# A change to a kernel

A Trainium2 kernel in Tile for eight cores. Each change is traced through the code before it is run; then its result is given, and at the end why.

## The inputs

From the reference program:

~~~python
kernel_name = 'mk_adj_resnorm_d2_adj_r2_e45fdf'
~~~

The reference program's inputs, by name, type and shape, before any split over the cores:

~~~text
x: bfloat16 [64, 128, 128]
adj: bfloat16 [64, 128, 128]
L0_gnn_widths: bfloat16 [20]
L0_gnn_offsets: bfloat16 [20]
L0_gnn_w_in2f: bfloat16 [128, 128]
L0_gnn_fw1: bfloat16 [20, 128]
L0_gnn_fb1: bfloat16 [128]
L0_gnn_fw2: bfloat16 [128, 128]
L0_gnn_fb2: bfloat16 [128]
L0_gnn_ow1: bfloat16 [128, 128]
L0_gnn_ob1: bfloat16 [128]
L0_gnn_ow2: bfloat16 [128, 128]
L0_gnn_ob2: bfloat16 [128]
L1_gnn_W: bfloat16 [128, 128]
L1_gnn_b: bfloat16 [128]
~~~

## The kernel

This version passes the check below. Parts that the changes do not touch are left out, as marked.

~~~python
import math
import concourse.bass as bass
import concourse.tile as tile
from concourse import mybir
from concourse.replica_groups import PhysicalAddress, get_dma_mask_from_physical, logical_to_physical_core_id
F32 = mybir.dt.float32
BF16 = mybir.dt.bfloat16
I16 = mybir.dt.int16
I32 = mybir.dt.int32
ACT = mybir.ActivationFunctionType
ALU = mybir.AluOpType
P = 128
B = 8
NS = 7
NO = 16
R = 20
LOG2 = math.log(2.0)
SQ = math.sqrt(math.pi) / 2
EPS = 1e-5
MAGIC = 1.5 * 2.0**23
CORES = [list(range(8))]
NC_ = 4
PE, AC, DV, PO = "pe", "act", "dve", "pool"
SLOTS = {"a": 1, "h": 2, "w": 2, "t": 4, "q": 1, "S": 3, "Z": 3}
HOP = {PE: 196, AC: 174, DV: 160, PO: 80}
class Plan:
    def __init__(self):
        self.ops, self.writers, self.tiles, self.rows, self.held = [], {}, {}, {}, {}
    def op(self, eng, cost, reads, writes, fn, tile=None, at=0, bias=0, row=None):
# ... lines 30 to 33 left out
        deps = [w for r in reads for w in self.writers.get(r, ())]
        deps += [w for r in writes for w in self.writers.get(r, ())]
        self.ops.append(dict(eng=eng, cost=cost, deps=sorted(set(deps)), fn=fn, at=at, tile=tile, bias=bias, prev=prev, keys=list(reads) + list(writes)))
# ... lines 37 to 40 left out
    def order(self):
        ops = self.ops
# ... lines 43 to 99 left out
def kernel(tc, ins, outs):
# ... lines 101 to 104 left out
    with tc.sbuf_pool(name="const", bufs=1) as cp, \
         tc.sbuf_pool(name="work", bufs=1) as wp, \
         tc.psum_pool(name="psum", bufs=1) as pp:
        def sb(name, shape, dt=BF16):
            return cp.tile(shape, dt, name=name)
# ... lines 110 to 112 left out
        prm = sb("prm", [R, P + 2])
        sp.dma_start(out=A[:, 0:4, :], in_=adj[:, 0:4, :])
        act.dma_start(out=A[:, 4:8, :], in_=adj[:, 4:8, :])
        sp.dma_start(out=prm[:, 0:P], in_=ins["L0_gnn_fw1"])
        sp.dma_start(out=prm[:, P:P + 1], in_=ins["L0_gnn_widths"].unsqueeze(1))
        sp.dma_start(out=prm[:, P + 1:P + 2], in_=ins["L0_gnn_offsets"].unsqueeze(1))
# ... lines 119 to 127 left out
        sp.dma_start(out=fb1[:], in_=ins["L0_gnn_fb1"].unsqueeze(1))
        sp.dma_start(out=fw2[:], in_=ins["L0_gnn_fw2"])
        sp.dma_start(out=rows[:, 0, :], in_=ins["L0_gnn_fb2"].unsqueeze(0))
        sp.dma_start(out=ow1[:], in_=ins["L0_gnn_ow1"])
        sp.dma_start(out=ob1[:], in_=ins["L0_gnn_ob1"].unsqueeze(1))
        sp.dma_start(out=ow2[:], in_=ins["L0_gnn_ow2"])
        sp.dma_start(out=rows[:, 1, :], in_=ins["L0_gnn_ob2"].unsqueeze(0))
        sp.dma_start(out=Wn[:], in_=ins["L1_gnn_W"])
        sp.dma_start(out=rows[:, 2, :], in_=ins["L1_gnn_b"].unsqueeze(0))
        ones = sb("ones", [P, P])
        avg = sb("avg", [P, P])
        ident = sb("ident", [P, P])
        halfpi = sb("halfpi", [P, 1], F32)
        zc = sb("zc", [P, 1], F32)
        epsc = sb("epsc", [P, 1], F32)
        mhalf = sb("mhalf", [P, 2], F32)
        nl = sb("nl", [P, 2, P])
# ... lines 145 to 151 stand in the diff
        KHI = K32[:].bitcast(BF16).rearrange("p (n t) -> p n t", t=2)
        c128 = sb("c128", [P, B, NS], I16)
        iotaS = sb("iotaS", [P, P, NS])
        tri = sb("tri", [P, P])
# ... lines 156 to 160 left out
        scl = sb("scl", [120, 1], F32)
        nbias = sb("nbias", [120, 1], F32)
        fw1_bd = sb("fw1_bd", [120, 6, P])
        AT = sb("AT", [P, B, P])
        ATf = AT[:].rearrange("p b i -> p (b i)")
# ... lines 166 to 169 left out
        dx = sb("dx", [P, 10, R, 6])
        sn = sb("sn", [P, 56], F32)
        YR = sb("YR", [P, B, 2, P])
        XT = sb("XT", [P, B, P])
        FT = sb("FT", [120, 10, P])
        fb1f = sb("fb1f", [P, 1], F32)
# ... lines 176 to 179 left out
        S0 = sb("S0", [P, 1])
        FB = sb("FB", [P, B, P])
        neg = sb("neg", [P, B, P])
        negc = sb("negc", [P, 1], F32)
# ... lines 184 to 194 stand in the diff
        OH = sb("OH", [P, B, P, NS])
        CW = sb("CW", [P, P])
        YC = sb("YC", [P, B, P])
        M = sb("M", [P, B, P])
# ... lines 199 to 209 left out
        ovc = sb("ovc", [P, 5], F32)
        ovb = sb("ovb", [P, 4])
        jrow = sb("jrow", [P, P], I16)
        OHJ = sb("OHJ", [P, B, P])
        ZO = sb("ZO", [P, P])
# ... lines 215 to 226 stand in the diff
        brow = sb("brow", [P, 2, P])
        rn = sb("rn", [P, B], F32)
        crow = sb("crow", [P, P])
        orow = sb("orow", [P, P])
        N = 2 * P
        EV = [sb(f"EV{c}", [P, 8, N]) for c in range(NC_)]
        AG = sb("AG", [P, NC_, N])
        ZW = sb("ZW", [P, P])
        ZT = sb("ZT", [P, P])
        T = {}
        pl = Plan()
        half = [pp.tile([P, 512], F32, name=f"half{k}") for k in range(2)]
        def ps(key, tag, shape=None, dt=F32):
# ... lines 240 to 245 left out
            T[key] = pp.tile(list(shape), dt, name=key.replace(".", "_"), tag=tag, bufs=SLOTS[tag])
            return T[key]
        def work(key, tag, shape, dt=BF16, bufs=4):
            T[key] = wp.tile(list(shape), dt, name=key.replace(".", "_"), tag=tag, bufs=SLOTS.get(tag, bufs))
# ... lines 250 to 252 left out
        def add(eng, cost, reads, writes, tile=None, at=0, bias=0, row=None):
            def deco(fn):
                pl.op(eng, cost, reads, writes, fn, tile, at, bias, row)
                return fn
            return deco
        def warm(t, n):
            for k in range(n):
                pe.matmul(t[:], lhsT=ones[:], rhs=ones[:].unsqueeze(1).to_broadcast([P, 4, P]), start=True, stop=True)
        for key, cost, fn in (
            ("ones", 141, lambda: dve.memset(ones[:], 1.0)),
            ("sel0", 385, lambda: dve.memset(sel6[:], 0.0)),
# ... lines 264 to 270 stand in the diff
            ("d80", 39, lambda: dve.memset(d8[:], 0.0)),
            ("FB", 335, lambda: dve.memset(FB[:], 0.0)),
            ("dr0", 39, lambda: dve.memset(dr[:], 0.0)),
        ):
            pl.op(DV, cost, [], [key], fn, bias=1e6 if key == "ones" else 0 if key in ("FB", "dr0") else 20000)
        for key, cost, fn in (
            ("ident", 238, lambda: pool.affine_select(out=ident[:], in_=ones[:], pattern=[[-1, P]], compare_op=ALU.is_equal,
# ... lines 278 to 286 left out
            ("tri", 238, lambda: pool.affine_select(out=tri[:], in_=ones[:], pattern=[[1, P]], compare_op=ALU.is_gt,
# ... lines 288 to 290 left out
            ("fb1f", 124, lambda: pool.tensor_copy(out=fb1f[:], in_=fb1[:])),
# ... lines 292 to 294 left out
        ):
            b = {"ident": 1e6, "K16": 9e5, "c128": 8e5, "iotaS": 7e5}.get(key, 0)
            pl.op(PO, cost, ["ones"], [key], fn, at={"fb1f": 6500, "ob1f": 9000}.get(key, 450), bias=b)
        @add(AC, 1283, [], ["sinld"], bias=1e6)
        def _():
            act.preload_act_table(ACT.Sin)
            act.dma_start(out=X[:], in_=ins["x"].rearrange("b i c -> i b c"))
        @add(DV, 131, ["ident"], ["selR"], bias=30000)
        def _():
            dve.tensor_copy(out=selR[:], in_=ident[0:R, 0:R].unsqueeze(2).to_broadcast([R, R, 6]))
        @add(DV, 131, ["ident", "sel0"], ["sel6"], bias=30000)
        def _():
            dve.tensor_copy(
                out=sel6[:].rearrange("p (a b) -> p a b", b=121)[:, :, 0:120].rearrange("p a (r u) -> p a r u", u=6)[:, :, :, 0],
                in_=ident[0:R, 0:R].unsqueeze(1).to_broadcast([R, 6, R]))
        ps("psw", "q")
        for h in range(2):
            @add(PE, 428 if h else 428 + 5 * 427, ["ident"] + (["psT"] if h else []), ["psT", f"psT{h}"], at=3600 if h else 650,
                 tile=("w", "psT") if h == 0 else None, bias=1e6)
            def _(h=h):
                if h == 0:
                    ps("psT", "w", (P, B, P), BF16)
                    warm(T["psw"], 5)
                for b in range(4 * h, 4 * h + 4):
                    pe.transpose(T["psT"][:, b, :], A[:, b, :], ident[:])
            @add(AC, 478, [f"psT{h}", "psT"], [f"AT{h}"], bias=1e6)
            def _(h=h):
                act.copy(out=AT[:, 4 * h:4 * h + 4, :], in_=T["psT"][:, 4 * h:4 * h + 4, :])
        for k in range(2):
            @add(PE, 330, ["sel6"], [f"psBD{k}"], at=4000, tile=("h", f"psBD{k}"))
            def _(k=k):
                t = ps(f"psBD{k}", "h")
                for u in range(3 * k, 3 * k + 3):
                    pe.matmul(t[0:120, (u % 3) * P:(u % 3 + 1) * P], lhsT=sel6[:, u * 120:(u + 1) * 120],
                              rhs=prm[:, 0:P], start=True, stop=True)
            @add(DV, 465, [f"psBD{k}"], [f"fw1{k}"])
            def _(k=k):
                dve.tensor_copy(out=fw1_bd[:, 3 * k:3 * k + 3, :].rearrange("p u g -> p (u g)"), in_=T[f"psBD{k}"][0:120, 0:3 * P])
        @add(PE, 350, ["AT0", "AT1", "selR", "ident"], ["psM"], at=5500, tile=("t", "psM"))
        def _():
            t = ps("psM", "t")
# ... lines 336 to 357 stand in the diff
                sl = slice(512 * h, 512 * h + 512)
                dve.scalar_tensor_tensor(out=KHI[:, sl, 1], in0=ATf[:, sl], scalar=5.0, in1=ATf[:, sl],
                                         op0=ALU.is_lt, op1=ALU.mult)
            @add(DV, 808, [f"K32{h}"], [f"K8{h}"])
            def _(h=h):
                for b in range(4 * h, 4 * h + 4):
                    dve.max(out=K8[:, b, :], in_=K32[:, b * P:(b + 1) * P])
        @add(DV, 98, ["K80", "K81", "d80"], ["d8"])
        def _():
            dve.tensor_scalar(out=d8[:, 0:56].rearrange("p (b s) -> p b s", s=NS), in0=K8h[:, :, 0:NS, 1], scalar1=0.0,
                              scalar2=None, op0=ALU.max)
        @add(DV, 381, ["d8"], ["dx"])
        def _():
            dve.tensor_copy(out=dx[:], in_=d8[:].rearrange("p (g u) -> p g u", u=6).unsqueeze(2).to_broadcast([P, 10, R, 6]))
        @add(AC, 1040, ["AT0", "AT1", "sinld", "halfpi"], ["SR"])
        def _():
            act.activation(YR[:, :, 1, :], AT[:], ACT.Sin, bias=halfpi[:], scale=-math.pi / 10)
        @add(AC, 233 + 1283, ["d8", "SR"], ["sn", "derf"], bias=1000)
        def _():
            act.activation(sn[:], d8[:, 0:56], ACT.Sin, bias=halfpi[:], scale=-math.pi / 10)
            act.preload_act_table(ACT.Derivative_Erf)
        for g, (g0, g1) in enumerate(((0, 4), (4, 8), (8, 10))):
            @add(PE, mm(128 * (g1 - g0)) + (427 * 3 if g == 0 else 0), ["dx", "ident"], [f"psD{g}"], tile=("h", f"psD{g}"))
            def _(g=g, g0=g0, g1=g1):
                t = ps(f"psD{g}", "h")
                if g == 0:
                    warm(t, 1)
                for q in range(g0, g1):
                    pe.matmul(t[0:120, (q - g0) * P:(q - g0 + 1) * P], lhsT=dx[:, q, :, :].rearrange("p r u -> p (r u)"),
                              rhs=ident[:], start=True, stop=True)
            @add(AC, 365 if g == 2 else 700, [f"psD{g}", "scl", "derf"], [f"FT{g}"] + ([] if g < 2 else []))
            def _(g=g, g0=g0, g1=g1):
                act.activation(FT[:, g0:g1, :].rearrange("p g n -> p (g n)"), T[f"psD{g}"][0:120, 0:(g1 - g0) * P],
                               ACT.Derivative_Erf, bias=nbias[:], scale=scl[:])
        @add(AC, 1283, ["FT0", "FT1", "FT2"], ["spld"])
        def _():
            act.preload_act_table(ACT.Softplus)
        @add(PE, 860, ["ident"], ["psX"], at=5500, tile=("w", "psX"))
        def _():
            t = ps("psX", "w", (P, B, P), BF16)
            for b in range(B):
                pe.transpose(t[:, b, :], X[:, b, :], ident[:])
        @add(AC, 904, ["psX"], ["XT"])
        def _():
            act.copy(out=XT[:], in_=T["psX"][:])
        for h in range(2):
            @add(PE, 428, ["XT"], [f"psY{h}"], at=6000, tile=("aw"[h], f"psY{h}"))
            def _(h=h):
                t = ps(f"psY{h}", "aw"[h])
                for b in range(4):
                    pe.matmul(t[:, b * P:(b + 1) * P], lhsT=XT[:, 4 * h + b, :], rhs=w_in[:], start=True, stop=True)
            @add(DV, 602, [f"psY{h}"], [f"Y{h}"])
            def _(h=h):
                dve.tensor_copy(out=YR[:, 4 * h:4 * h + 4, 0, :], in_=T[f"psY{h}"][:].rearrange("p (b f) -> p b f", f=P))
        @add(DV, 185, ["K80", "K81", "c128"], ["idx2"])
        def _():
            dve.tensor_tensor(out=idx2[:], in0=K8l[:, :, 0:NS, 0].unsqueeze(2).to_broadcast([P, B, 2, NS]),
                              in1=c128[:].unsqueeze(2).to_broadcast([P, B, 2, NS]), op=ALU.subtract)
# ... lines 416 to 424 left out
            def _(b=b):
                pool.tensor_tensor(out=YW[:, b, :, :], in0=YR[:, b, 0:1, :].to_broadcast([P, NS, P]),
                                   in1=w2[:, b, 0, :].unsqueeze(2).to_broadcast([P, NS, P]), op=ALU.mult)
# ... lines 428 to 433 left out
        for key, t, w, row, at in (("crow", crow, fw2, 0, 7500), ("orow", orow, ow2, 1, 9500)):
            @add(PE, 330, ["nl0", "nl1", "ones"], ["ps" + key], at=at, tile=("t", "ps" + key))
            def _(key=key, w=w, row=row):
                psC = ps("ps" + key, "t")
# ... lines 438 to 440 left out
            @add(AC, 158, ["ps" + key], [key + "h"])
            def _(key=key, t=t):
                act.copy(out=t[:], in_=T["ps" + key][:, 0:P])
            @add(DV, 202, [key + "h", "ps" + key], [key])
            def _(key=key, t=t):
                dve.tensor_tensor(out=t[64:128, :], in0=T["ps" + key][64:128, 0:P], in1=t[64:128, :], op=ALU.subtract)
        @add(PE, 60, ["fw10", "FT2"], ["psZ"], tile=("t", "psZ"))
        def _():
            pe.matmul(ps("psZ", "t")[:, 0:1], lhsT=fw1_bd[:, 2, :], rhs=FT[:, 9, 0:1], start=True, stop=True)
        @add(AC, 145, ["psZ", "spld", "fb1f"], ["S0"])
        def _():
            act.activation(S0[:], T["psZ"][:, 0:1], ACT.Softplus, bias=fb1f[:], scale=SQ)
        @add(PE, 115, ["S0", "crow", "avg"], ["psZ2"], tile=("t", "psZ2"))
        def _():
            t = ps("psZ2", "t")
            pe.matmul(t[:, 0:P], lhsT=avg[:], rhs=crow[:], start=True, stop=False)
            pe.matmul(t[:, 0:P], lhsT=S0[:, 0:1].to_broadcast([P, P]), rhs=fw2[:], start=False, stop=True)
        @add(AC, 158, ["psZ2"], ["CW"])
        def _():
            act.copy(out=CW[:], in_=T["psZ2"][:, 0:P])
        @add(DV, 602, ["CW", "Y0", "Y1"], ["YC"])
        def _():
            dve.tensor_tensor(out=YC[:], in0=YR[:, :, 0, :], in1=CW[:].unsqueeze(1).to_broadcast([P, B, P]), op=ALU.mult)
        @add(DV, 335, ["AT0", "AT1"], ["M"])
        def _():
            dve.tensor_scalar(out=M[:], in0=AT[:], scalar1=0.0, scalar2=None, op0=ALU.is_equal)
        span = [(u // 2, (0, 4) if u % 2 == 0 else (4, NS)) for u in range(2 * B)]
        for u, (b, (s0, s1)) in enumerate(span):
# ... lines 469 to 471 left out
            @add(PE, mm(n * P), ["fw10", "fw11"] + [f"FT{min(q // 24, 2)}" for q in qs], [f"pH{u}"], tile=("h", f"pH{u}"), row="pH")
            def _(u=u, qs=qs):
                t = ps(f"pH{u}", "h")
                for k, q in enumerate(qs):
                    pe.matmul(t[:, k * P:(k + 1) * P], lhsT=fw1_bd[:, q % 6, :], rhs=FT[:, q // 6, :], start=True, stop=True)
            @add(AC, 145 + 106 * n, [f"pH{u}", "fb1f", "spld"], [f"S{u}"], tile=("S", f"S{u}"), row="S")
            def _(u=u, n=n):
                t = work(f"S{u}", "S", [P, 512])
                act.activation(t[:, 0:n * P], T[f"pH{u}"][:, 0:n * P], ACT.Softplus, bias=fb1f[:], scale=SQ)
            @add(PE, mm(2 * n * P), [f"S{u}", "crow", "avg"], [f"pW{u}"], tile=("w", f"pW{u}"), row="pW")
            def _(u=u, n=n):
                t = ps(f"pW{u}", "w")
                pe.matmul(t[:, 0:n * P], lhsT=avg[:], rhs=crow[:].unsqueeze(1).to_broadcast([P, n, P]), start=True, stop=False)
# ... lines 485 to 491 stand in the diff
                                  in1=YW[:, b, s0:s1, :], op=ALU.mult)
            @add(PE, mm(n * P) + (115 if u % 4 == 3 else 0), [f"Z{u}", f"OH{b}"] + (["YC", "M"] if u % 4 == 3 else []), [f"psA{c}"],
                 tile=("a", f"psA{c}") if u % 4 == 0 else None, row="psA")
            def _(u=u, b=b, c=c, k=k, n=n, s0=s0):
                if u % 4 == 0:
                    ps(f"psA{c}", "a")
                t = T[f"psA{c}"]
                for s in range(n):
                    pe.matmul(t[:, k * P:(k + 1) * P], lhsT=T[f"Z{u}"][:, s, :], rhs=OH[:, b, :, s0 + s],
                              start=(u % 4 == 0 and s == 0), stop=False)
                if u % 4 == 3:
                    for kk in range(2):
                        pe.matmul(t[:, kk * P:(kk + 1) * P], lhsT=YC[:, 2 * c + kk, :], rhs=M[:, 2 * c + kk, :], start=False,
                                  stop=(kk == 1))
            if u % 4 == 3:
                @add(AC, 264, [f"psA{c}", "nf"], [f"AG{c}"])
                def _(c=c):
                    act.activation(AG[:, c, :], T[f"psA{c}"][:, 0:N], ACT.Copy, scale=nf[:])
        for b in range(B):
            @add(DV, 263, [f"K8{b // 4}"], ["KO"])
            def _(b=b):
                dve.scalar_tensor_tensor(out=KO[:, b, :], in0=K32[:, b * P:(b + 1) * P], scalar=K8[:, b, 7:8],
                                         in1=K32[:, b * P:(b + 1) * P], op0=ALU.is_lt, op1=ALU.mult)
        for d in range(len(pl.ops) - B, len(pl.ops)):
            pl.ops[d]["deps"] = [x for x in pl.ops[d]["deps"] if x < len(pl.ops) - B]
        @add(DV, 77, ["K80", "K81"], ["O8a"])
        def _():
            dve.max(out=O8[:, 0:8], in_=K8[:, :, 7])
        @add(DV, 1135, ["KO"], ["O8b"])
        def _():
            dve.max(out=O8[:, 8:16], in_=KO[:].rearrange("p b i -> p (b i)"))
        for k, o8 in enumerate(("O8a", "O8b")):
            @add(DV, 77, [o8], [f"ov{k}"])
            def _(k=k):
                dve.tensor_scalar(out=ov[:, 8 * k:8 * k + 8], in0=OHI[:, 8 * k:8 * k + 8, 1], scalar1=0.0, scalar2=0.0,
                                  op0=ALU.is_gt, op1=ALU.add, accum_out=cnt[:, k:k + 1])
        @add(DV, 70, ["ov0", "ov1"], ["cntb"])
        def _():
            dve.tensor_copy(out=cntb[:], in_=cnt[:])
        @add(DV, 77, ["ov0", "ov1"], ["big0"])
        def _():
            dve.tensor_scalar(out=big[:].rearrange("p k s -> p (k s)"), in0=ov[:], scalar1=-1000.0, scalar2=1000.0,
                              op0=ALU.mult, op1=ALU.add)
# ... lines 535 to 546 stand in the diff
        @add(PE, 60, ["cntb", "ffb", "ones"], ["psFl"], tile=("t", "psFl"))
        def _():
            t = ps("psFl", "t")
            for k, v in enumerate((cntb[:, 0:1], cntb[:, 1:2], ffb[:])):
                pe.matmul(t[:, 0:1], lhsT=ones[:], rhs=v, start=(k == 0), stop=(k == 2))
        @add(DV, 77, ["psFl"], ["nf"])
        def _():
            dve.tensor_scalar(out=nf[:], in0=T["psFl"][:, 0:1], scalar1=-1.0, scalar2=None, op0=ALU.is_lt)
        @add(DV, 77, ["psFl"], ["flag"])
        def _():
            dve.tensor_scalar(out=flag[:], in0=T["psFl"][:, 0:1], scalar1=-1.0, scalar2=None, op0=ALU.is_gt)
        def dense():
# ... lines 559 to 600 stand in the diff
            pe.matmul(psS[:, 0:1], lhsT=tri[:], rhs=cntb[:, 0:1], start=True, stop=False)
            pe.matmul(psS[:, 0:1], lhsT=tri[:], rhs=cntb[:, 1:2], start=False, stop=False)
            pe.matmul(psS[:, 1:2], lhsT=tri[:], rhs=cntb[:, 0:1], start=False, stop=False)
            pe.matmul(psS[:, 1:2], lhsT=tri[:], rhs=cntb[:, 1:2], start=False, stop=False)
            pe.matmul(psS[:, 1:2], lhsT=ident[:], rhs=cntb[:, 0:1], start=False, stop=True)
        @add(DV, 85, ["psS", "big"], ["posb"])
        def _():
            dve.tensor_tensor(out=posb[:].rearrange("p (k s) -> p k s", s=8),
                              in0=T["psS"][:, 0:2].unsqueeze(2).to_broadcast([P, 2, 8]), in1=big[:], op=ALU.add)
        @add(DV, 1135, ["posb", "iotaO"], ["PS"])
        def _():
            dve.tensor_tensor(out=PS[:], in0=iotaO[:], in1=posb[:].unsqueeze(1).to_broadcast([P, P, NO]), op=ALU.is_equal)
        @add(DV, 77, ["O8a", "O8b"], ["cb"])
        def _():
            dve.tensor_single_scalar(out=cb[:], in_=O16[:, :, 0], scalar=896, op=ALU.bitwise_and)
        @add(DV, 77, ["O8a", "O8b"], ["vals0"])
        def _():
            dve.tensor_copy(out=vals[:, :, 0], in_=OHI[:, :, 1])
        @add(DV, 77, ["cb"], ["vals2"])
        def _():
            dve.tensor_copy(out=vals[:, :, 2], in_=cb[:])
        @add(DV, 85, ["cb"], ["vals1"])
        def _():
            dve.tensor_tensor(out=vals[:, :, 1], in0=O16[:, :, 0], in1=cb[:], op=ALU.subtract)
        @add(PE, 920, ["PS", "vals0", "vals1", "vals2", "vals3"], ["psV"], tile=("t", "psV"))
        def _():
            t = ps("psV", "t")
            for s in range(NO):
                pe.matmul(t[:, 0:4], lhsT=PS[:, :, s], rhs=vals[:, s, :], start=(s == 0), stop=(s == NO - 1))
        @add(DV, 69, ["psV"], ["ovc"])
        def _():
            dve.tensor_copy(out=ovc[:, 0:4], in_=T["psV"][:, 0:4])
# ... lines 633 to 651 stand in the diff
            pe.matmul(t[:, 0:P], lhsT=ovb[:, 2:3].to_broadcast([P, P]), rhs=ident[:], start=True, stop=False)
            pe.matmul(t[:, 0:P], lhsT=ovb[:, 3:4].to_broadcast([P, P]), rhs=ident[:], start=False, stop=True)
        @add(DV, 198, ["psJ"], ["jrow"])
        def _():
            dve.tensor_copy(out=jrow[:], in_=T["psJ"][:, 0:P])
        @add(DV, 602, ["jrow", "jcolx"], ["OHJ"])
        def _():
            dve.tensor_tensor(out=OHJ[:], in0=jcolx[:], in1=jrow[:].unsqueeze(1).to_broadcast([P, B, P]), op=ALU.is_equal)
        @add(PE, 900, ["OHJ", "Y0", "Y1", "SR"], ["psG"], tile=("t", "psG"))
        def _():
            t = ps("psG", "t")
            for b in range(B):
                pe.matmul(t[:, 0:2 * P], lhsT=OHJ[:, b, :], rhs=YR[:, b, :, :].rearrange("p t f -> p (t f)"),
                          start=(b == 0), stop=(b == B - 1))
        @add(AC, 158, ["psG"], ["YG"])
        def _():
            act.copy(out=YG[:], in_=T["psG"][:, 0:P])
        @add(DV, 263, ["psG", "iota", "ovc"], ["wov0"])
        def _():
            dve.scalar_tensor_tensor(out=sg[:], in0=iota[:, 0:P], scalar=ovc[:, 1:2], in1=T["psG"][:, P:2 * P],
                                     op0=ALU.is_equal, op1=ALU.mult, accum_out=wov[:])
        @add(DV, 70, ["wov0"], ["wov"])
        def _():
            dve.tensor_tensor(out=wov[:], in0=wov[:], in1=wov[:], op=ALU.mult)
# ... lines 676 to 693 stand in the diff
            pe.matmul(t[:, 0:P], lhsT=avg[:], rhs=crow[:], start=True, stop=False)
            pe.matmul(t[:, 0:P], lhsT=So[:], rhs=fw2[:], start=False, stop=True)
        @add(DV, 202, ["pWo", "YG"], ["ZO"])
        def _():
            dve.tensor_tensor(out=ZO[:], in0=T["pWo"][:, 0:P], in1=YG[:], op=ALU.mult)
        @add(PE, 60, ["ZO"], ["psZT"], tile=("t", "psZT"))
        def _():
            pe.transpose(ps("psZT", "t", (P, P), BF16), ZO[:], ident[:])
        @add(AC, 158, ["psZT"], ["ZT"])
        def _():
            act.copy(out=ZT[:], in_=T["psZT"])
        @add(PE, 60, ["ZT"], ["psZW"], at=9500, tile=("t", "psZW"))
        def _():
            pe.matmul(ps("psZW", "t")[:, 0:P], lhsT=ZT[:], rhs=ow1[:], start=True, stop=True)
        @add(AC, 158, ["psZW", "nf"], ["ZW"])
        def _():
            act.activation(ZW[:], T["psZW"][:, 0:P], ACT.Copy, scale=nf[:])
        @add(PO, 1849, ["rn", "ident"], ["DG"])
        def _():
            pool.tensor_tensor(out=DG[:], in0=ident[:].unsqueeze(1).to_broadcast([P, B, P]),
                               in1=rn[:].unsqueeze(2).to_broadcast([P, B, P]), op=ALU.mult)
        for h in range(4):
            @add(PE, mm(256), ["DG"], [f"psN{h}"], tile=("t", f"psN{h}"))
            def _(h=h):
                t = ps(f"psN{h}", "t")
                for b in range(2):
                    pe.matmul(t[:, b * P:(b + 1) * P], lhsT=A[:, 2 * h + b, :], rhs=DG[:, 2 * h + b, :], start=True, stop=True)
            @add(AC, 264, [f"psN{h}"], [f"AN{h}"])
            def _(h=h):
                act.copy(out=AN[:, 2 * h:2 * h + 2, :].rearrange("p b f -> p (b f)"), in_=T[f"psN{h}"])
        @add(PE, 120, ["ident", "ones"], ["psWT"], at=11000, tile=("t", "psWT"))
        def _():
            pe.transpose(ps("psWT", "t", (P, P), BF16), Wn[:], ident[:])
        @add(AC, 316, ["psWT"], ["WT2"])
        def _():
            act.copy(out=WT2[:, 0, :], in_=T["psWT"])
            act.activation(WT2[:, 1, :], T["psWT"], ACT.Copy, scale=0.01)
        @add(PE, 60, ["ones"], ["psB"], at=11000, tile=("t", "psB"))
        def _():
            pe.matmul(ps("psB", "t")[:, 0:P], lhsT=ones[0:1, :], rhs=rows[:, 2, :], start=True, stop=True)
        @add(AC, 316, ["psB"], ["brow"])
        def _():
            act.activation(brow[:, 0, :], T["psB"][:, 0:P], ACT.Copy, scale=0.5)
            act.activation(brow[:, 1, :], T["psB"][:, 0:P], ACT.Copy, scale=0.005)
# ... lines 738 to 758 left out
                def _():
                    rs = work(key + ".rs", "rs", [P, 2], F32)
                    act.activation(rs[:], T[key + ".mv"][:, :, 1], ACT.Sqrt, bias=epsc[:], scale=1.0)
# ... lines 762 to 781 left out
        for c in range(NC_):
# ... lines 783 to 791 left out
            def _(c=c):
                t = work(f"S2.{c}", "S2", [P, N])
                act.activation(t[:], T[f"ps2.{c}"][:, 0:N], ACT.Softplus, bias=ob1f[:], scale=1.0)
# ... lines 795 to 807 left out
            @add(PE, mm(N), [f"X1.{c}", f"AN{c}"], [f"psG1.{c}"], tile=(tg, f"psG1.{c}"))
            def _(c=c, lo=lo, tg=tg):
                t = ps(f"psG1.{c}", tg)
                for b in range(2):
                    pe.matmul(t[:, b * P:(b + 1) * P], lhsT=T[f"X1.{c}"][:, b, :], rhs=AN[:, lo + b, :], start=True, stop=True)
            @add(AC, 264, [f"psG1.{c}"], [f"G1.{c}"])
            def _(c=c):
                act.copy(out=work(f"G1.{c}", "G1", [P, N])[:], in_=T[f"psG1.{c}"][:, 0:N])
            @add(PE, 3 * mm(N), [f"G1.{c}", "WT2", "brow", "avg"], [f"psO.{c}", f"psOd.{c}"], tile=(tg, f"psO.{c}"))
            def _(c=c, tg=tg):
                t = ps(f"psO.{c}", tg)
                pe.matmul(t[:, 0:N], lhsT=avg[:], rhs=brow[:, 0:1, :].to_broadcast([P, 2, P]), start=True, stop=False)
# ... lines 820 to 823 left out
            @add(AC, 264, [f"psO.{c}"], [f"U.{c}"])
            def _(c=c):
                act.activation(work(f"U.{c}", "U", [P, N])[:], T[f"psO.{c}"][:, 0:N], ACT.Relu, scale=0.99)
            @add(PE, 5 * mm(N), [f"G1.{c}", f"X1.{c}", "WT2", "brow", "avg", f"psOd.{c}"], [f"psQ.{c}"], tile=("qhwa"[c], f"psQ.{c}"))
            def _(c=c, tw=tw):
                t = ps(f"psQ.{c}", "qhwa"[c])
                pe.matmul(t[:, 0:N], lhsT=avg[:], rhs=brow[:, 1:2, :].to_broadcast([P, 2, P]), start=True, stop=False)
                for b in range(2):
                    for q in range(2):
                        pe.matmul(t[64 * b:64 * b + 64, q * P:(q + 1) * P], lhsT=ident[:, q:P:2], rhs=T[f"X1.{c}"][:, b, :],
# ... lines 834 to 838 left out
            @add(PE, mm(N), [f"U.{c}", "ident"], [f"psQ.{c}"])
            def _(c=c):
                pe.matmul(T[f"psQ.{c}"][:, 0:N], lhsT=ident[:], rhs=T[f"U.{c}"][:], start=False, stop=True)
            def src2(c=c):
                return [T[f"psQ.{c}"][:, q * P:(q + 1) * P] for q in range(2)]
            def dst2(c=c):
                return EV[c][:, 0, :].rearrange("p (t f) -> p t f", f=P)
            norm(f"psQ.{c}", src2, dst2, False)
            apply(f"psQ.{c}", f"OUT.{c}", src2, dst2, c)
            @add(PO, 100, [f"OUT.{c}"], [f"EV.{c}"], row="EV")
            def _(c=c):
                send(c)
        EN = mybir.EngineType
        ov_ = out.rearrange("(r c b) (h t) f -> c (b h) r (t f)", c=NC_, b=2, t=2)
        cc = None
        def send(c):
            for arm in tc.SwitchCoreId([EN.Pool, EN.SP]):
                rank = arm.logical % 8
                node = dict(node_id=arm.node_id_4)
# ... lines 858 to 863 left out
                else:
                    cc.wait_entry_barrier(synchronizes=[EV[c][:, 1:8, :]])
                    cc.wait_inc(cc.sems[c], sum(m.bit_count() for m in masks[1:]), acquire=[EV[c][:, 1:8, :]])
# ... lines 867 to 876 stand in the diff
~~~

## The check

Each version is built for the chip and then run in the instruction-level simulator with its race detector on. The run must end, and the outputs must be finite and agree with the reference within bounds. A version can fail by a data race, a semaphore race, a deadlock, NaN or inf, wrong values, a read of memory that it has not written, or a refusal by the build. The simulator fills memory that was never written with NaN and refuses most reads of bytes that still belong to an earlier tile. Tile gives a tile its slot at its first write; tiles of one tag take their slots in the order in which the code first writes them, while other ready work may be reordered; a deadlock over slots is found when the kernel is built.

## Change 1, to the kernel above

~~~diff
--- before.py
+++ after.py
@@ -145,7 +145,6 @@
         sel6 = sb("sel6", [R, 6 * 121])
         selR = sb("selR", [R, R, 6])
         d8 = sb("d8", [P, 60])
-        einv = sb("einv", [P, R], F32)
         hi = float(-0.69140625)
         K32 = sb("K32", [P, B * P], F32)
         K16 = K32[:].bitcast(I16).rearrange("p (n t) -> p n t", t=2)
@@ -184,11 +183,12 @@
         ffb = sb("ffb", [P, 1])
         nf = sb("nf", [P, 1], F32)
         flag = sb("flag", [P, 1], I32)
-        dr = sb("dr", [P, 66])
-        dxr = sb("dxr", [P, 11, R, 6])
-        FTr = sb("FTr", [120, 11, P])
-        wr = sb("wr", [P, 64], F32)
-        kr = sb("kr", [P, 64], F32)
+        dr = sb("dr", [P, 6])
+        dxr = sb("dxr", [P, R, 6])
+        yr = sb("yr", [P, P])
+        FTr = sb("FTr", [120, P])
+        wr = sb("wr", [P, 4], F32)
+        kr = sb("kr", [P, 4], F32)
         Sr = sb("Sr", [P, 512])
         Zr = sb("Zr", [P, 4, P])
         YW = sb("YW", [P, B, NS, P])
@@ -215,12 +215,9 @@
         OHI2 = sb("OHI2", [P, B * P])
         wov = sb("wov", [P, 1], F32)
         sg = sb("sg", [P, P])
-        dxo = sb("dxo", [P, R], F32)
-        FOT = sb("FOT", [P, R])
-        FO = sb("FO", [R, P])
+        FO = sb("FO", [120, P])
         So = sb("So", [P, P])
         YG = sb("YG", [P, P])
-        ro = sb("ro", [P, 2, R], F32)
         AN = sb("AN", [P, B, P])
         DG = sb("DG", [P, B, P])
         WT2 = sb("WT2", [P, 2, P])
@@ -264,7 +261,6 @@
             ("halfpi", 8, lambda: dve.memset(halfpi[:], math.pi / 2)),
             ("epsc", 8, lambda: dve.memset(epsc[:], EPS)),
             ("mhalf", 9, lambda: dve.memset(mhalf[:], -0.5)),
-            ("einv", 28, lambda: dve.memset(einv[:], math.exp(-1.0))),
             ("nl0", 141, lambda: dve.memset(nl[:, 0, :], hi)),
             ("nl1", 141, lambda: dve.memset(nl[:, 1, :], -LOG2 - hi)),
             ("avg", 141, lambda: dve.memset(avg[:], 1.0 / 64)),
@@ -336,22 +332,16 @@
             for b in range(B):
                 pe.matmul(t[:, b:b + 1], lhsT=AT[:, b, :], rhs=ones[:, 0:1], start=True, stop=True)
             pe.matmul(t[0:120, 8:10], lhsT=selR[:].rearrange("p r u -> p (r u)"), rhs=prm[:, P:P + 2], start=True, stop=True)
-            for k in range(2):
-                pe.matmul(t[:, 10 + k * R:10 + (k + 1) * R], lhsT=prm[:, P + k:P + k + 1].to_broadcast([R, P]),
-                          rhs=ident[0:R, 0:R], start=True, stop=True)
         @add(DV, 460, ["psM"], ["scl"])
         def _():
             t = T["psM"]
             dve.reciprocal(scl[:], t[0:120, 8:9])
             dve.tensor_scalar(out=scl[:], in0=scl[:], scalar1=math.sqrt(0.5), scalar2=None, op0=ALU.mult)
             dve.scalar_tensor_tensor(out=nbias[:], in0=t[0:120, 9:10], scalar=-1.0, in1=scl[:], op0=ALU.mult, op1=ALU.mult)
-        @add(DV, 500, ["psM"], ["ro", "rn"])
+        @add(DV, 80, ["psM"], ["rn"])
         def _():
             t = T["psM"]
-            dve.reciprocal(ro[:, 0, :], t[:, 10:10 + R])
             dve.reciprocal(rn[:], t[:, 0:B])
-            dve.tensor_copy(out=ro[:, 1, :], in_=t[:, 10 + R:10 + 2 * R])
-            dve.tensor_scalar(out=ro[:, 0, :], in0=ro[:, 0, :], scalar1=math.sqrt(0.5), scalar2=None, op0=ALU.mult)
         for h in range(2):
             @add(DV, 602, [f"AT{h}", "K16"], [f"K32{h}"])
             def _(h=h):
@@ -485,7 +475,7 @@
                 for s in range(n):
                     pe.matmul(t[:, s * P:(s + 1) * P], lhsT=T[f"S{u}"][:, s * P:(s + 1) * P], rhs=fw2[:], start=False,
                               stop=(s == n - 1))
-            @add(DV, 69 + 134 * n, [f"pW{u}", f"YW{b}"], [f"Z{u}"], tile=("Z", f"Z{u}"), row="Z")
+            @add(DV, 69 + 134 * n, [f"pW{u}", f"YW{b}"] + (["flag", "nf", "FB", "dr0"] if u == 2 else []), [f"Z{u}"], tile=("Z", f"Z{u}"), row="Z")
             def _(u=u, b=b, n=n, s0=s0, s1=s1):
                 t = work(f"Z{u}", "Z", [P, 4, P])
                 dve.tensor_tensor(out=t[:, 0:n, :], in0=T[f"pW{u}"][:, 0:n * P].rearrange("p (s f) -> p s f", f=P),
@@ -535,12 +525,17 @@
         @add(DV, 85, ["big0", "iota8"], ["big"])
         def _():
             dve.tensor_tensor(out=big[:], in0=big[:], in1=iota8[:], op=ALU.add)
-        @add(DV, 335, ["AT0", "AT1"], ["negc"])
-        def _():
-            dve.tensor_scalar(out=neg[:], in0=AT[:], scalar1=0.0, scalar2=0.0, op0=ALU.is_lt, op1=ALU.add, accum_out=negc[:])
-        @add(DV, 77, ["negc"], ["negm"])
-        def _():
-            dve.tensor_scalar(out=negc[:], in0=negc[:], scalar1=0.5, scalar2=1024.0, op0=ALU.is_gt, op1=ALU.mult)
+        @add(PO, 4090, ["AT0", "AT1"], ["negc"], bias=8000)
+        def _():
+            pool.tensor_scalar(out=neg[:], in0=AT[:], scalar1=0.0, scalar2=0.0, op0=ALU.is_lt, op1=ALU.add)
+        @add(PE, 400, ["negc", "ones"], ["psNg"], tile=("t", "psNg"))
+        def _():
+            t = ps("psNg", "t")
+            for b in range(B):
+                pe.matmul(t[:, 0:1], lhsT=neg[:, b, :], rhs=ones[:, 0:1], start=(b == 0), stop=(b == B - 1))
+        @add(DV, 77, ["psNg"], ["negm"])
+        def _():
+            dve.tensor_scalar(out=negc[:], in0=T["psNg"][:, 0:1], scalar1=0.5, scalar2=1024.0, op0=ALU.is_gt, op1=ALU.mult)
         @add(DV, 77, ["negm", "ov1"], ["ffb"])
         def _():
             dve.scalar_tensor_tensor(out=ffb[:], in0=ov[:, 15:16], scalar=1024.0, in1=negc[:], op0=ALU.mult, op1=ALU.add)
@@ -559,42 +554,36 @@
             q = T["psw"]
             rv = nc.values_load(flag[0:1, 0:1], min_val=0, max_val=1)
             with tc.If(rv != 0):
-                with tc.For_i(0, 16, 1) as r:
-                    dve.tensor_copy(out=dr[:, 0:64].rearrange("p (b s) -> p b s", s=8), in_=AT[:, :, bass.ds(r * 8, 8)])
-                    dve.tensor_copy(out=dxr[:], in_=dr[:].rearrange("p (g u) -> p g u", u=6).unsqueeze(2).to_broadcast([P, 11, R, 6]))
-                    dve.tensor_scalar(out=kr[:], in0=dr[:, 0:64], scalar1=0.1, scalar2=MAGIC, op0=ALU.mult, op1=ALU.add)
-                    dve.tensor_scalar(out=kr[:], in0=kr[:], scalar1=MAGIC, scalar2=None, op0=ALU.subtract)
-                    dve.scalar_tensor_tensor(out=wr[:], in0=kr[:], scalar=-10.0, in1=dr[:, 0:64], op0=ALU.mult, op1=ALU.add)
-                    dve.tensor_scalar(out=wr[:], in0=wr[:], scalar1=-5.0, scalar2=5.0, op0=ALU.max, op1=ALU.min)
-                    dve.tensor_scalar(out=kr[:], in0=wr[:], scalar1=-1.0, scalar2=None, op0=ALU.mult)
-                    dve.tensor_tensor(out=wr[:], in0=wr[:], in1=kr[:], op=ALU.max)
-                    act.preload_act_table(ACT.Sin)
-                    act.activation(wr[:], wr[:], ACT.Sin, bias=halfpi[:], scale=-math.pi / 10)
-                    dve.scalar_tensor_tensor(out=kr[:], in0=dr[:, 0:64], scalar=5.0, in1=wr[:], op0=ALU.is_lt, op1=ALU.mult)
-                    dve.tensor_tensor(out=wr[:], in0=kr[:], in1=wr[:], op=ALU.mult)
-                    act.preload_act_table(ACT.Derivative_Erf)
-                    for g in range(0, 11, 4):
-                        n = min(4, 11 - g)
-                        for k in range(n):
-                            pe.matmul(q[0:120, k * P:(k + 1) * P], lhsT=dxr[:, g + k, :, :].rearrange("p r u -> p (r u)"),
-                                      rhs=ident[:], start=True, stop=True)
-                        act.activation(FTr[:, g:g + n, :].rearrange("p g n -> p (g n)"), q[0:120, 0:n * P], ACT.Derivative_Erf,
-                                       bias=nbias[:], scale=scl[:])
-                    act.preload_act_table(ACT.Softplus)
-                    for g in range(16):
+                with tc.For_i(0, B, 1) as b:
+                    with tc.For_i(0, P, 4) as i:
+                        dve.tensor_copy(out=dr[:, 0:4].unsqueeze(1), in_=AT[:, bass.ds(b, 1), bass.ds(i, 4)])
+                        dve.tensor_copy(out=yr[:].unsqueeze(1), in_=YR[:, bass.ds(b, 1), 0, :])
+                        dve.tensor_copy(out=dxr[:], in_=dr[:].unsqueeze(1).to_broadcast([P, R, 6]))
+                        dve.tensor_scalar(out=kr[:], in0=dr[:, 0:4], scalar1=0.1, scalar2=MAGIC, op0=ALU.mult, op1=ALU.add)
+                        dve.tensor_scalar(out=kr[:], in0=kr[:], scalar1=MAGIC, scalar2=None, op0=ALU.subtract)
+                        dve.scalar_tensor_tensor(out=wr[:], in0=kr[:], scalar=-10.0, in1=dr[:, 0:4], op0=ALU.mult, op1=ALU.add)
+                        dve.tensor_scalar(out=wr[:], in0=wr[:], scalar1=-5.0, scalar2=5.0, op0=ALU.max, op1=ALU.min)
+                        dve.scalar_tensor_tensor(out=wr[:], in0=wr[:], scalar=-1.0, in1=wr[:], op0=ALU.mult, op1=ALU.max)
+                        act.preload_act_table(ACT.Sin)
+                        act.activation(wr[:], wr[:], ACT.Sin, bias=halfpi[:], scale=-math.pi / 10)
+                        dve.scalar_tensor_tensor(out=kr[:], in0=dr[:, 0:4], scalar=5.0, in1=wr[:], op0=ALU.is_lt, op1=ALU.mult)
+                        dve.tensor_tensor(out=wr[:], in0=kr[:], in1=wr[:], op=ALU.mult)
+                        act.preload_act_table(ACT.Derivative_Erf)
+                        pe.matmul(q[0:120, 0:P], lhsT=dxr[:].rearrange("p r u -> p (r u)"), rhs=ident[:], start=True, stop=True)
+                        act.activation(FTr[:], q[0:120, 0:P], ACT.Derivative_Erf, bias=nbias[:], scale=scl[:])
+                        act.preload_act_table(ACT.Softplus)
                         for k in range(4):
-                            pe.matmul(q[:, k * P:(k + 1) * P], lhsT=fw1_bd[:, (4 * g + k) % 6, :], rhs=FTr[:, (4 * g + k) // 6, :],
-                                      start=True, stop=True)
+                            pe.matmul(q[:, k * P:(k + 1) * P], lhsT=fw1_bd[:, k, :], rhs=FTr[:], start=True, stop=True)
                         act.activation(Sr[:], q[:], ACT.Softplus, bias=fb1f[:], scale=SQ)
                         pe.matmul(q[:], lhsT=avg[:], rhs=crow[:].unsqueeze(1).to_broadcast([P, 4, P]), start=True, stop=False)
                         for k in range(4):
                             pe.matmul(q[:, k * P:(k + 1) * P], lhsT=Sr[:, k * P:(k + 1) * P], rhs=fw2[:], start=False, stop=(k == 3))
                         for k in range(4):
-                            dve.scalar_tensor_tensor(out=Zr[:, k, :], in0=q[:, k * P:(k + 1) * P], scalar=wr[:, 4 * g + k:4 * g + k + 1],
-                                                     in1=YR[:, g // 2, 0, :], op0=ALU.mult, op1=ALU.mult)
+                            dve.scalar_tensor_tensor(out=Zr[:, k, :], in0=q[:, k * P:(k + 1) * P], scalar=wr[:, k:k + 1],
+                                                     in1=yr[:], op0=ALU.mult, op1=ALU.mult)
                         for k in range(4):
                             pe.matmul(q[:, k:k + 1], lhsT=Zr[:, k, :], rhs=ones[:, 0:1], start=True, stop=True)
-                        dve.tensor_copy(out=FB[:, g // 2, bass.ds(r * 8 + 4 * (g % 2), 4)], in_=q[:, 0:4])
+                        dve.tensor_copy(out=FB[:, bass.ds(b, 1), bass.ds(i, 4)], in_=q[:, 0:4].unsqueeze(1))
         @add(PE, 130, ["cntb", "tri", "ident"], ["psS"], tile=("t", "psS"))
         def _():
             psS = ps("psS", "t")
@@ -633,19 +622,9 @@
         @add(DV, 69, ["psV"], ["ovb"])
         def _():
             dve.tensor_copy(out=ovb[:], in_=T["psV"][:, 0:4])
-        @add(DV, 150, ["ovc", "ro"], ["dxo0"])
-        def _():
-            dve.scalar_tensor_tensor(out=dxo[:], in0=ro[:, 1, :], scalar=ovc[:, 0:1], in1=ro[:, 0, :], op0=ALU.subtract,
-                                     op1=ALU.mult)
-        @add(DV, 90, ["dxo0"], ["dxo"])
-        def _():
-            dve.tensor_tensor(out=dxo[:], in0=dxo[:], in1=dxo[:], op=ALU.mult)
         @add(DV, 70, ["ovc"], ["ovc4"])
         def _():
             dve.tensor_tensor(out=ovc[:, 4:5], in0=ovc[:, 1:2], in1=ovc[:, 2:3], op=ALU.add)
-        @add(PO, 3529, ["dxo", "einv"], ["FOT"])
-        def _():
-            pool.tensor_tensor(out=FOT[:], in0=einv[:], in1=dxo[:], op=ALU.pow)
         @add(PE, 115, ["ovb", "ident"], ["psJ"], tile=("t", "psJ"))
         def _():
             t = ps("psJ", "t")
@@ -676,18 +655,20 @@
         @add(DV, 456, ["wov", "ovc4"], ["OHI2"])
         def _():
             dve.tensor_scalar(out=OHI2[:], in0=iota[:], scalar1=ovc[:, 4:5], scalar2=wov[:], op0=ALU.is_equal, op1=ALU.mult)
-        @add(PE, 60, ["FOT", "ident"], ["psF"], tile=("t", "psF"))
-        def _():
-            pe.transpose(ps("psF", "t", (P, P), BF16)[0:R, :], FOT[:], ident[:])
-        @add(DV, 131, ["psF"], ["FO"])
-        def _():
-            dve.tensor_copy(out=FO[:], in_=T["psF"][0:R, :])
+        @add(PE, 60, ["ovb", "ident"], ["psF"], tile=("t", "psF"))
+        def _():
+            pe.matmul(ps("psF", "t")[0:120, 0:P], lhsT=ovb[:, 0:1].to_broadcast([P, 120]), rhs=ident[:], start=True, stop=True)
+        @add(AC, 2 * 1283 + 264, ["psF", "spld", "scl"], ["FO"])
+        def _():
+            act.preload_act_table(ACT.Derivative_Erf)
+            act.activation(FO[:], T["psF"][0:120, 0:P], ACT.Derivative_Erf, bias=nbias[:], scale=scl[:])
+            act.preload_act_table(ACT.Softplus)
         @add(PE, 60, ["FO"], ["pHo"], tile=("t", "pHo"))
         def _():
-            pe.matmul(ps("pHo", "t")[:, 0:P], lhsT=prm[:, 0:P], rhs=FO[:], start=True, stop=True)
-        @add(AC, 251, ["pHo", "spld"], ["So"])
-        def _():
-            act.activation(So[:], T["pHo"][:, 0:P], ACT.Softplus, bias=fb1f[:], scale=1.0)
+            pe.matmul(ps("pHo", "t")[:, 0:P], lhsT=fw1_bd[:, 0, :], rhs=FO[:], start=True, stop=True)
+        @add(AC, 251, ["pHo", "spld", "fb1f"], ["So"])
+        def _():
+            act.activation(So[:], T["pHo"][:, 0:P], ACT.Softplus, bias=fb1f[:], scale=SQ)
         @add(PE, 115, ["So", "crow"], ["pWo"], tile=("t", "pWo"))
         def _():
             t = ps("pWo", "t")
@@ -867,10 +848,8 @@
                     sp.dma_start(out=ov_[c], in_=EV[c][:])
         with tc.manual_schedule(engines={EN.PE, EN.Activation, EN.DVE, EN.Pool}):
             with tc.collective(replica_groups=CORES, shared_outs=[e[:] for e in EV], sems=NC_) as cc:
-                checked = False
                 for _, o in pl.order():
-                    if not checked and any(k.startswith("ps2.") for k in o["keys"]):
-                        checked = True
+                    if "Z2" in o["keys"]:
                         dense()
                     T["slot"] = o.get("slot")
                     o["fn"]()
~~~

### Trace

1. The hunks in order.
 - `einv` goes: tile and memset.
 - `dr` [P,6], `dxr` [P,R,6], `FTr` [120,P], `wr` and `kr` [P,4] shrink; `yr` [P,P] is new.
 - `dxo`, `FOT` and `ro` go; `FO` becomes [120,P].
 - `psM` loses columns 10 to 49; the op writing `rn` loses the `ro` lines.
 - `Z2` gains reads `flag`, `nf`, `FB`, `dr0`.
 - `neg` moves to Pool; a PE sum into new tile `psNg` (tag `t`) follows, and `negm` reads it.
 - `dense` becomes two nested loops over `b` and `i`, four columns per trip.
 - The overflow path replaces Pool `pow` and a transpose by a broadcast matmul and `Derivative_Erf`; `pHo` uses `fw1_bd[:, 0, :]`.
 - The `checked` guard goes; `dense()` is called where `"Z2" in o["keys"]`.

2. Is the dense branch executed? `psFl` sums counts and nonnegative flags, so it is at least 0. `nf` is `psFl < -1`, hence 0, and `flag` is `psFl > -1`, hence 1. These constants stand in the passing version too. The branch always runs, and `FB` must carry the result.

3. Index check of the new loop.
 - First trip, b=0, i=0: `dr[:, 0:4].unsqueeze(1)` is [P,1,4], and so is `AT[:, ds(0,1), ds(0,4)]`.
 - Columns 4 and 5 of `dr` keep the zero of memset `dr0`, so `dxr[p,r,u]` is finite for all six u.
 - The transpose matmul has lhsT [P,120], giving q[0:120,0:128], row (r,u).
 - `fw1_bd[:, k, :]`, k=0..3, picks rows u=k of the block-diagonal weight, matching column i+k.
 - Middle trip, b=3, i=64 writes FB[:,3,64:68]. The last, b=7, i=124, ends at 128.
 - The old form wrote FB[:, g//2, 8r+4(g%2)+k] from AT at the same place, so the mapping agrees.

4. Are the loop's operands ordered and legal?
 - `wr` is folded in place as max(-wr, wr), the absolute value, element on element.
 - `q` is one 512-column fp32 bank. Each group starts before it accumulates: `avg` with `start=True` over all 512 columns, then four adds.
 - The four closing one-column matmuls each use `start=True`. The Trainium skill's PSUM page says such a start clears status bits over the bank and leaves data alone, so finished columns survive.
 - DVE reads of `q` for `Zr` precede the writes of columns 0..3, and the framework supplies that write-after-read wait.
 - `yr` is written before `Zr` reads it. Closed.

5. Activation tables. Each trip loads Sin, then Derivative_Erf, then Softplus, and ends in Softplus. The FO op loads Derivative_Erf and restores Softplus within one function, after `spld`. Any Softplus op emitted next finds its set, whether or not the branch was taken. The pages on ScalarE say a missing set gives wrong values without a fault, but that a pass normally puts a load before every activation that needs one; this restoration is present in any case.

6. Overflow path. `ovb[:, 0:1].to_broadcast([P,120])` times `ident` puts value n at column n on all 120 rows. `scl` and `nbias` hold one entry per (r,u), and `fw1_bd[:, 0, :]` keeps u=0. Derivative_Erf carries 2/sqrt(pi), which Softplus scale `SQ` undoes, as the S tiles do. `pHo` does not list `fw10`. Its read is emitted late: FO needs `spld`, hence all FT tiles, whose `psD` tiles share the two `h` slots that `psBD0` and `psBD1` took earlier (`at=4000`). Very probably ordered, though the allocator's lines are left out.

7. Negative test. Pool reads `AT` in SBUF and writes `neg` in SBUF, so no PSUM touch. `psNg[m]` is the sum over b and p of neg[p,b,m]: per column instead of per partition. `ones` sums across partitions afterwards, so any negative entry still raises `psFl` by at least 1024. `negc` is now written by `negm` itself before `ffb` reads it. Closed.

8. How often does `dense()` run? `keys` holds reads and writes. The `Z2` op writes "Z2", and the u=2 `psA` op reads `f"Z{u}"`, also "Z2". "psZ2" is another string. So two calls are emitted, one ahead of each op. Does the second spoil anything? It rewrites dr, wr, q and FB from unchanged AT, YR and weights, so FB is identical. `psw` is still held: tag `q` is next used by `psQ.0`, which follows G1.0 and ps2. The open accumulation in `psA0` lives in tag `a`, another bank. Extra time only: 2 x 256 trips.

9. Is FB complete before its reader? The old anchor was the first `ps2.` op. `AG0` needs `psA0` through u=3, whose rows follow u=2, so if `ps2.0` takes `AG0` or anything later, both calls precede it. The FB reader itself is in left-out lines.

10. Is `flag` written before the first call? `deps` are taken from `self.writers` when the op is added, and `flag` and `nf` are added after `Z2`. By that line alone these two reads bind to nothing, while `FB` and `dr0` bind. Yet the existing `AG` op also names `nf` ahead of its writer, and a read of unwritten `nf` there would fail the check. So either `order` (left out) resolves keys, or timing orders them. Here `negc` starts on Pool with bias 8000 as soon as AT exists, ahead of the YW products that `Z2` also needs. This is not settled by the printed lines.

11. Is `Y1` written before dense reads all YR? `Z2` reads `YW1`, from batch 1 only. `psY1` (`at=6000`) takes a `w` slot, and pW0 to pW2 use the same tag later, so `Y1` should be emitted first. Likely closed by the plan, not by an explicit key.

12. Removed names: no printed line still uses `ro`, `einv`, `dxo` or `FOT`. SBUF shrinks.

13. Weighing. Arithmetic, shapes, tables and PSUM use hold, and the duplicated call is idempotent. The riskiest new access is `values_load(flag[0:1, 0:1])` at the earlier anchor, relying on `["flag", "nf", "FB", "dr0"]`. If the plan ignored the forward key, an unwritten read would come first. The passing code's own forward `nf` makes resolution the likelier reading. The forecast is a pass, with that read as the main exposure.

Verdict before the run: it passes the check (chance of passing: 64 in 100).

### Result

The version read memory that it had not written, or went out of bounds.

~~~text
concourse.bass_interp.WorkerFailure: Worker process crashed during simulation: 1 (exit code 1), 2 (exit code 1), 3 (exit code 1), 4 (exit code 1), 5 (exit code 1), 6 (exit code 1), 7 (exit code 1), 8 (exit code 1)
Worker 1 raised RuntimeError: Attempt to read data for sbuf tensor flag_170 (id: 57) accessed memory that's uninitialized
(The other workers' errors are in this exception's `raised`, and on stderr.)
~~~

## Trying a fix

Step 10 holds: all eight workers read `flag` unwritten. `Z2` is added before the ops writing `flag` and `nf`, so `writers.get` gives it no edge to either. The writers must be added first; this also binds `nf` for each `AG`. Step 11's `Y1` gets an edge too.

~~~diff
--- before.py
+++ after.py
@@ -455,4 +455,57 @@
         def _():
             dve.tensor_scalar(out=M[:], in0=AT[:], scalar1=0.0, scalar2=None, op0=ALU.is_equal)
+        for b in range(B):
+            @add(DV, 263, [f"K8{b // 4}"], ["KO"])
+            def _(b=b):
+                dve.scalar_tensor_tensor(out=KO[:, b, :], in0=K32[:, b * P:(b + 1) * P], scalar=K8[:, b, 7:8],
+                                         in1=K32[:, b * P:(b + 1) * P], op0=ALU.is_lt, op1=ALU.mult)
+        for d in range(len(pl.ops) - B, len(pl.ops)):
+            pl.ops[d]["deps"] = [x for x in pl.ops[d]["deps"] if x < len(pl.ops) - B]
+        @add(DV, 77, ["K80", "K81"], ["O8a"])
+        def _():
+            dve.max(out=O8[:, 0:8], in_=K8[:, :, 7])
+        @add(DV, 1135, ["KO"], ["O8b"])
+        def _():
+            dve.max(out=O8[:, 8:16], in_=KO[:].rearrange("p b i -> p (b i)"))
+        for k, o8 in enumerate(("O8a", "O8b")):
+            @add(DV, 77, [o8], [f"ov{k}"])
+            def _(k=k):
+                dve.tensor_scalar(out=ov[:, 8 * k:8 * k + 8], in0=OHI[:, 8 * k:8 * k + 8, 1], scalar1=0.0, scalar2=0.0,
+                                  op0=ALU.is_gt, op1=ALU.add, accum_out=cnt[:, k:k + 1])
+        @add(DV, 70, ["ov0", "ov1"], ["cntb"])
+        def _():
+            dve.tensor_copy(out=cntb[:], in_=cnt[:])
+        @add(DV, 77, ["ov0", "ov1"], ["big0"])
+        def _():
+            dve.tensor_scalar(out=big[:].rearrange("p k s -> p (k s)"), in0=ov[:], scalar1=-1000.0, scalar2=1000.0,
+                              op0=ALU.mult, op1=ALU.add)
+        @add(DV, 85, ["big0", "iota8"], ["big"])
+        def _():
+            dve.tensor_tensor(out=big[:], in0=big[:], in1=iota8[:], op=ALU.add)
+        @add(PO, 4090, ["AT0", "AT1"], ["negc"], bias=8000)
+        def _():
+            pool.tensor_scalar(out=neg[:], in0=AT[:], scalar1=0.0, scalar2=0.0, op0=ALU.is_lt, op1=ALU.add)
+        @add(PE, 400, ["negc", "ones"], ["psNg"], tile=("t", "psNg"))
+        def _():
+            t = ps("psNg", "t")
+            for b in range(B):
+                pe.matmul(t[:, 0:1], lhsT=neg[:, b, :], rhs=ones[:, 0:1], start=(b == 0), stop=(b == B - 1))
+        @add(DV, 77, ["psNg"], ["negm"])
+        def _():
+            dve.tensor_scalar(out=negc[:], in0=T["psNg"][:, 0:1], scalar1=0.5, scalar2=1024.0, op0=ALU.is_gt, op1=ALU.mult)
+        @add(DV, 77, ["negm", "ov1"], ["ffb"])
+        def _():
+            dve.scalar_tensor_tensor(out=ffb[:], in0=ov[:, 15:16], scalar=1024.0, in1=negc[:], op0=ALU.mult, op1=ALU.add)
+        @add(PE, 60, ["cntb", "ffb", "ones"], ["psFl"], tile=("t", "psFl"))
+        def _():
+            t = ps("psFl", "t")
+            for k, v in enumerate((cntb[:, 0:1], cntb[:, 1:2], ffb[:])):
+                pe.matmul(t[:, 0:1], lhsT=ones[:], rhs=v, start=(k == 0), stop=(k == 2))
+        @add(DV, 77, ["psFl"], ["nf"])
+        def _():
+            dve.tensor_scalar(out=nf[:], in0=T["psFl"][:, 0:1], scalar1=-1.0, scalar2=None, op0=ALU.is_lt)
+        @add(DV, 77, ["psFl"], ["flag"])
+        def _():
+            dve.tensor_scalar(out=flag[:], in0=T["psFl"][:, 0:1], scalar1=-1.0, scalar2=None, op0=ALU.is_gt)
         span = [(u // 2, (0, 4) if u % 2 == 0 else (4, NS)) for u in range(2 * B)]
         for u, (b, (s0, s1)) in enumerate(span):
@@ -476,5 +529,5 @@
                     pe.matmul(t[:, s * P:(s + 1) * P], lhsT=T[f"S{u}"][:, s * P:(s + 1) * P], rhs=fw2[:], start=False,
                               stop=(s == n - 1))
-            @add(DV, 69 + 134 * n, [f"pW{u}", f"YW{b}"] + (["flag", "nf", "FB", "dr0"] if u == 2 else []), [f"Z{u}"], tile=("Z", f"Z{u}"), row="Z")
+            @add(DV, 69 + 134 * n, [f"pW{u}", f"YW{b}"] + (["flag", "nf", "FB", "dr0", "Y1"] if u == 2 else []), [f"Z{u}"], tile=("Z", f"Z{u}"), row="Z")
             def _(u=u, b=b, n=n, s0=s0, s1=s1):
                 t = work(f"Z{u}", "Z", [P, 4, P])
@@ -498,57 +551,4 @@
                 def _(c=c):
                     act.activation(AG[:, c, :], T[f"psA{c}"][:, 0:N], ACT.Copy, scale=nf[:])
-        for b in range(B):
-            @add(DV, 263, [f"K8{b // 4}"], ["KO"])
-            def _(b=b):
-                dve.scalar_tensor_tensor(out=KO[:, b, :], in0=K32[:, b * P:(b + 1) * P], scalar=K8[:, b, 7:8],
-                                         in1=K32[:, b * P:(b + 1) * P], op0=ALU.is_lt, op1=ALU.mult)
-        for d in range(len(pl.ops) - B, len(pl.ops)):
-            pl.ops[d]["deps"] = [x for x in pl.ops[d]["deps"] if x < len(pl.ops) - B]
-        @add(DV, 77, ["K80", "K81"], ["O8a"])
-        def _():
-            dve.max(out=O8[:, 0:8], in_=K8[:, :, 7])
-        @add(DV, 1135, ["KO"], ["O8b"])
-        def _():
-            dve.max(out=O8[:, 8:16], in_=KO[:].rearrange("p b i -> p (b i)"))
-        for k, o8 in enumerate(("O8a", "O8b")):
-            @add(DV, 77, [o8], [f"ov{k}"])
-            def _(k=k):
-                dve.tensor_scalar(out=ov[:, 8 * k:8 * k + 8], in0=OHI[:, 8 * k:8 * k + 8, 1], scalar1=0.0, scalar2=0.0,
-                                  op0=ALU.is_gt, op1=ALU.add, accum_out=cnt[:, k:k + 1])
-        @add(DV, 70, ["ov0", "ov1"], ["cntb"])
-        def _():
-            dve.tensor_copy(out=cntb[:], in_=cnt[:])
-        @add(DV, 77, ["ov0", "ov1"], ["big0"])
-        def _():
-            dve.tensor_scalar(out=big[:].rearrange("p k s -> p (k s)"), in0=ov[:], scalar1=-1000.0, scalar2=1000.0,
-                              op0=ALU.mult, op1=ALU.add)
-        @add(DV, 85, ["big0", "iota8"], ["big"])
-        def _():
-            dve.tensor_tensor(out=big[:], in0=big[:], in1=iota8[:], op=ALU.add)
-        @add(PO, 4090, ["AT0", "AT1"], ["negc"], bias=8000)
-        def _():
-            pool.tensor_scalar(out=neg[:], in0=AT[:], scalar1=0.0, scalar2=0.0, op0=ALU.is_lt, op1=ALU.add)
-        @add(PE, 400, ["negc", "ones"], ["psNg"], tile=("t", "psNg"))
-        def _():
-            t = ps("psNg", "t")
-            for b in range(B):
-                pe.matmul(t[:, 0:1], lhsT=neg[:, b, :], rhs=ones[:, 0:1], start=(b == 0), stop=(b == B - 1))
-        @add(DV, 77, ["psNg"], ["negm"])
-        def _():
-            dve.tensor_scalar(out=negc[:], in0=T["psNg"][:, 0:1], scalar1=0.5, scalar2=1024.0, op0=ALU.is_gt, op1=ALU.mult)
-        @add(DV, 77, ["negm", "ov1"], ["ffb"])
-        def _():
-            dve.scalar_tensor_tensor(out=ffb[:], in0=ov[:, 15:16], scalar=1024.0, in1=negc[:], op0=ALU.mult, op1=ALU.add)
-        @add(PE, 60, ["cntb", "ffb", "ones"], ["psFl"], tile=("t", "psFl"))
-        def _():
-            t = ps("psFl", "t")
-            for k, v in enumerate((cntb[:, 0:1], cntb[:, 1:2], ffb[:])):
-                pe.matmul(t[:, 0:1], lhsT=ones[:], rhs=v, start=(k == 0), stop=(k == 2))
-        @add(DV, 77, ["psFl"], ["nf"])
-        def _():
-            dve.tensor_scalar(out=nf[:], in0=T["psFl"][:, 0:1], scalar1=-1.0, scalar2=None, op0=ALU.is_lt)
-        @add(DV, 77, ["psFl"], ["flag"])
-        def _():
-            dve.tensor_scalar(out=flag[:], in0=T["psFl"][:, 0:1], scalar1=-1.0, scalar2=None, op0=ALU.is_gt)
         def dense():
             q = T["psw"]
@@ -850,5 +850,5 @@
             with tc.collective(replica_groups=CORES, shared_outs=[e[:] for e in EV], sems=NC_) as cc:
                 for _, o in pl.order():
-                    if "Z2" in o["keys"]:
+                    if "Z2" in o["keys"] and "pW2" in o["keys"]:
                         dense()
                     T["slot"] = o.get("slot")
~~~

The writers are now added before `span`, so `Z2` waits for `flag`, `nf` and `Y1`, and each `AG` waits for `nf`. Naming `pW2` in the anchor leaves one call of `dense()`, ahead of `Z2`. SBUF and PSUM totals stay. The new edges change the planned order, whose left-out allocator could meet another timing assumption or a slot cycle; the one loop nest and the moved negative test have also not yet run to the end. A pass is likelier than not. Chance of passing: 66 in 100.

The patched version passed the check.

The run confirms that the load of `flag` now follows its write; the patched version was not run on a chip. This cures the fault. It gives up freedom of `Z2` before `Y1` and the second call of `dense()`; no run tested either alone. Two phrases in the cause go too far: "all eight workers read `flag`" (the error printed is Worker 1's) and "must be added first" (`deps` can be extended later). `pHo` still omits `fw10`.

## Why change 1 failed

The rule is in `Plan.op`: `deps` is filled from `self.writers.get(r, ())` at registration, so a key whose writer comes later gives no edge and no error. Before the change `dense()` stood at the first `ps2.` op. No printed edge put `flag` ahead of it there; the reads of the `ps2.` op are in left-out lines.

A chip would be harmed: Tile sees no earlier write of `flag`, so nothing makes the load wait, and stale SBUF bytes would decide the `If` (not run).

The trace in hindsight. Step 10 found the place and quoted the rule ("By that line alone these two reads bind to nothing"), then left open whether `order` resolves keys or timing orders them. Step 13 took the existing `"nf"` read on the `AG` op as a sign that forward keys resolve. It shows no such thing: that key was equally empty until the patched version registered the writer of `nf` first. In the version before the change, `AG0` comes after `psA0`'s u=3 row, so timing probably kept `nf` first. The printed lookup and the registration order of `Z2` and `flag` were enough to see that `deps` gave `Z2` no edge to the write; that the left-out `order` adds none either is what the failing run shows.

The forecast of a pass rested on that reading. Step 8's two calls of `dense()` stand by the code for the failing version; the patched version keeps one, so its run says nothing about the second. Step 10's "starts on Pool with bias 8000 as soon as AT exists" was unsupported, since the scheduling lines are left out.

To carry over. When a change moves an emission point earlier and guards it with dependency keys, check that each key's writer is already registered where the edge is computed; a lookup with an empty default drops a forward key silently.
